# A change to a kernel

A Trainium2 kernel in raw Bass. Each change is traced through the code before it is run; then its result is given, and at the end why.

## The inputs

From the reference program:

~~~python
kernel_name = 'mk_dlrm_tower_d1_rec_r8_4de1dd'
~~~

The reference program's inputs, by name, type and shape:

~~~text
dense_ctx: float32 [1024, 16]
ids: int32 [1024, 39]
tbl_0: float32 [1000, 16]
tbl_1: float32 [125000, 16]
tbl_2: float32 [12500, 16]
tbl_3: float32 [12500, 16]
tbl_4: float32 [125000, 16]
tbl_5: float32 [1250, 16]
tbl_6: float32 [1000, 16]
tbl_7: float32 [12500, 16]
tbl_8: float32 [12500, 16]
tbl_9: float32 [125000, 16]
tbl_10: float32 [125000, 16]
tbl_11: float32 [12500, 16]
tbl_12: float32 [1000, 16]
tbl_13: float32 [1250, 16]
tbl_14: float32 [1000, 16]
tbl_15: float32 [125000, 16]
tbl_16: float32 [125000, 16]
tbl_17: float32 [1250, 16]
tbl_18: float32 [12500, 16]
tbl_19: float32 [12500, 16]
tbl_20: float32 [1250, 16]
tbl_21: float32 [1250, 16]
tbl_22: float32 [1250, 16]
tbl_23: float32 [12500, 16]
tbl_24: float32 [1250, 16]
tbl_25: float32 [125000, 16]
tbl_26: float32 [125000, 16]
tbl_27: float32 [125000, 16]
tbl_28: float32 [12500, 16]
tbl_29: float32 [1250, 16]
tbl_30: float32 [12500, 16]
tbl_31: float32 [125000, 16]
tbl_32: float32 [1000, 16]
tbl_33: float32 [1000, 16]
tbl_34: float32 [1250, 16]
tbl_35: float32 [12500, 16]
tbl_36: float32 [125000, 16]
tbl_37: float32 [125000, 16]
tbl_38: float32 [1000, 16]
W_top1: float32 [272, 512]
b_top1: float32 [512]
W_top2: float32 [512, 256]
b_top2: float32 [256]
W_top3: float32 [256, 1]
L0_rec_W0: float32 [128, 1521]
L0_rec_W1: float32 [128, 4992]
~~~

## The kernel

This version passes the check below.

~~~python
from contextlib import ExitStack
import concourse.bass as bass
from concourse import mybir
F32 = mybir.dt.float32
BF16 = mybir.dt.bfloat16
I32 = mybir.dt.int32
ALU = mybir.AluOpType
ACT = mybir.ActivationFunctionType
P = 128
FIELDS = 39
WIDTH = 16
BATCH = 1024
TILES = BATCH // P
CHUNKS = 4
CB = P // CHUNKS
COLS = WIDTH * CB
BLOCKS = 4
BB = CB // BLOCKS
PARTS = 3
R = 3
GROUPS = 7
PAIRS = R * FIELDS
GROUP_ROWS = [PAIRS] * 6 + [2 * FIELDS]
LEFTS, RIGHTS = 2, 4
ITEMS = LEFTS + RIGHTS
SUM_ORDER = [(0, 0), (0, 4), (1, 1), (1, 5), (2, 2), (2, 6), (3, 3)]
PF = PARTS * FIELDS
J = FIELDS + 1
H = 128
HID1, HID2 = 512, 256
M1, M2 = HID1 // P, HID2 // P
HALF = WIDTH // 2
SMALL = 16
SP = 125
DEPTHS = (8, 10)
BATCHES = ((0, 4), (4, 10), (10, 16))
HOTS = 4
HALF_SMALL = SMALL // 2
C_PICK = 0
C_SPREAD = C_PICK + ITEMS * PAIRS
C_IDENT = C_SPREAD + J
C_MASK = C_IDENT + P
C_ROWS = C_MASK + BB
C_ALL = C_ROWS + sum(DEPTHS)
def build(nc, ids, ids_small, tables, consts, w0a, w0b, w1, dense, wt1, wtd, b1, wt2, b2, wt3, out):
    depth = [t.shape[0] // SP for t in tables[0:SMALL]]
    first_slot = [sum(depth[0:f]) for f in range(SMALL + 1)]
    slots = first_slot[SMALL]
    rows_at = [sum(DEPTHS[0:DEPTHS.index(d)]) for d in depth]
    with ExitStack() as ctx:
        def sb(name, shape, dt=F32):
            return ctx.enter_context(nc.sbuf_tensor(name, shape, dt))
        def pb(name):
            return ctx.enter_context(nc.psum_tensor(name, [P, 512], F32))
        def sem(name):
            return ctx.enter_context(nc.semaphore(name))
        ids_sb = sb("ids_sb", [P, TILES, FIELDS], I32)
        rows_now = sb("rows_now", [P, 2, FIELDS], I32)
        consts_sb = sb("consts_sb", [P, C_ALL])
        consts_bf = sb("consts_bf", [P, C_MASK], BF16)
        emb = sb("emb", [P, 2, FIELDS, WIDTH])
        rest = sb("rest", [P, FIELDS, WIDTH])
        parts = sb("parts", [P, PARTS, FIELDS, WIDTH], BF16)
        cols = sb("cols", [P, P, WIDTH], BF16)
        left = sb("left", [P, LEFTS, COLS])
        pairs = sb("pairs", [P, 2, GROUPS, COLS])
        w0 = sb("w0", [P, GROUPS, H])
        w0_other = sb("w0_other", [P, GROUPS, H])
        w1_sb = sb("w1_sb", [P, FIELDS, H])
        spread_e = sb("spread_e", [P, 2, BLOCKS, J, BB])
        x1_sb = sb("x1_sb", [P, BLOCKS, H])
        gram = sb("gram", [P, J, P])
        z2_sb = sb("z2_sb", [P, P])
        dense_sb = sb("dense_sb", [WIDTH, BATCH])
        wtd_sb = sb("wtd_sb", [WIDTH, HID1])
        dense_part = sb("dense_part", [P, M1, BATCH])
        wt1_sb = sb("wt1_sb", [P, 2, HID1])
        b1_sb = sb("b1_sb", [P, M1])
        wt2_sb = sb("wt2_sb", [P, M1, HID2])
        b2_sb = sb("b2_sb", [P, M2])
        wt3_sb = sb("wt3_sb", [P, M2])
        hid1_sum = sb("hid1_sum", [P, M1, P])
        hid1 = sb("hid1", [P, M1, P])
        hid2 = sb("hid2", [P, M2, P])
        y_sb = sb("y_sb", [1, BATCH])
        F16 = mybir.dt.float16
        gram_flat = gram[:].rearrange("p j b -> p (j b)")
        small_tab = gram_flat[:, 0:slots * WIDTH].rearrange("p (m d) -> p m d", d=WIDTH)
        small_rest = gram_flat[:, slots * WIDTH:2 * slots * WIDTH].rearrange("p (m d) -> p m d", d=WIDTH)
        pairs_flat = pairs[:].rearrange("p u g n -> p (u g n)")
        small_words = slots * PARTS * WIDTH // 2
        small_parts = pairs_flat[:, 0:small_words].bitcast(BF16).rearrange("p (m a d) -> p m a d", a=PARTS, d=WIDTH)
        ids_words = SMALL * P // 2
        ids_f16 = pairs_flat[:, small_words:small_words + ids_words].bitcast(F16).rearrange("p (f b) -> p f b", b=P)
        ids_rep = pairs_flat[:, small_words + ids_words:small_words + 3 * ids_words].bitcast(I32)
        spread_flat = spread_e[:].rearrange("p u q j b -> p (u q j b)")
        rows_words = sum(DEPTHS) * P // 2
        row_numbers = spread_flat[:, 0:rows_words].bitcast(F16).rearrange("p (m b) -> p m b", b=P)
        hot = sb("hot", [P, HOTS, max(DEPTHS), P], BF16)
        pick_ps = [pb("pick_ps0"), pb("pick_ps1")]
        x1_ps = [pb("x1_ps0"), pb("x1_ps1")]
        gram_ps = [pb("gram_ps0"), pb("gram_ps1")]
        spread_ps = pb("spread_ps")
        misc_ps = pb("misc_ps")
        ids_loaded = sem("ids_loaded")
        consts_loaded = sem("consts_loaded")
        ids_rep_loaded = sem("ids_rep_loaded")
        small_loaded = [sem(f"small_loaded{n}") for n in range(len(BATCHES))]
        small_step = sem("small_step")
        small_rested = sem("small_rested")
        hot_done = sem("hot_done")
        hot_used = sem("hot_used")
        small_copied = sem("small_copied")
        dense_loaded = sem("dense_loaded")
        w0_loaded = sem("w0_loaded")
        w1_loaded = sem("w1_loaded")
        mlp_loaded = sem("mlp_loaded")
        constants_ready = sem("constants_ready")
        w0_ready = sem("w0_ready")
        dense_done = sem("dense_done")
        dense_copied = sem("dense_copied")
        rows_ready = sem("rows_ready")
        rows_seen = sem("rows_seen")
        gathered = [sem("gathered0"), sem("gathered1")]
        emb_read = sem("emb_read")
        split_step = sem("split_step")
        split_done = sem("split_done")
        turned = sem("turned")
        cols_copied = sem("cols_copied")
        cols_copied_2 = sem("cols_copied_2")
        picked = sem("picked")
        left_copied = sem("left_copied")
        pairs_done = sem("pairs_done")
        spread_done = sem("spread_done")
        diag_done = sem("diag_done")
        x1_done = sem("x1_done")
        x1_copied = sem("x1_copied")
        gram_done = sem("gram_done")
        gram_copied = sem("gram_copied")
        z2_done = sem("z2_done")
        z2_copied = sem("z2_copied")
        hid1_done = sem("hid1_done")
        hid1_added = sem("hid1_added")
        hid1_ready = sem("hid1_ready")
        hid2_done = sem("hid2_done")
        hid2_ready = sem("hid2_ready")
        score_done = sem("score_done")
        score_copied = sem("score_copied")
        stored = sem("stored")
        block = ctx.enter_context(nc.Block())
        def turned_view(bank):
            return bank[0:PF, :].bitcast(BF16).rearrange("p (d b) -> p b d", b=P)
        @block.sync
        def _(sp):
            sp.dma_start(ids_sb[:], ids).then_inc(ids_loaded, 16)
            sp.dma_start(ids_rep, ids_small.to_broadcast([P, SMALL * P])).then_inc(ids_rep_loaded, 16)
            sp.dma_start(consts_sb[:], consts).then_inc(consts_loaded, 16)
            for n, (lo, hi) in enumerate(BATCHES):
                for f in range(lo, hi):
                    sp.dma_start(small_tab[0:SP, first_slot[f]:first_slot[f + 1], :],
                                 tables[f].rearrange("(p m) d -> p m d", p=SP)).then_inc(small_loaded[n], 16)
                if n == 0:
                    for dst, src in ((dense_sb[:], dense), (wtd_sb[:], wtd), (b1_sb[:], b1)):
                        sp.dma_start(dst, src).then_inc(dense_loaded, 16)
            for dst, src in ((w0[0:PAIRS], w0a), (w0_other[0:PAIRS], w0b)):
                sp.dma_start(dst, src).then_inc(w0_loaded, 16)
            sp.dma_start(w1_sb[:], w1).then_inc(w1_loaded, 16)
            for dst, src in ((wt1_sb[:], wt1), (wt2_sb[:], wt2), (b2_sb[:], b2), (wt3_sb[:], wt3)):
                sp.dma_start(dst, src).then_inc(mlp_loaded, 16)
            sp.wait_ge(score_copied, TILES)
            sp.dma_start(out, y_sb[:]).then_inc(stored, 16)
            sp.wait_ge(stored, 16)
        @block.gpsimd
        def _(pool):
            def gather(k, parity, fields=range(FIELDS)):
                nc.gpsimd.tensor_copy(rows_now[:, parity:parity + 1, :], ids_sb[:, bass.ds(k, 1), :]
                                      ).then_inc(rows_ready, 1)
                pool.wait_ge(rows_ready, k + 1)
                pool.sem_inc(rows_seen, 1)
                for f in fields:
                    pool.indirect_dma_start(
                        out=emb[:, parity, f, :], out_offset=None, in_=tables[f],
                        in_offset=bass.IndirectOffsetOnAxis(ap=rows_now[:, parity, f:f + 1], axis=0),
                    ).then_inc(gathered[parity], 16)
            pool.wait_ge(ids_loaded, 16)
            gather(0, 0, range(SMALL, FIELDS))
            gather(1, 1)
            with pool.Fori(1, TILES // 2) as pair:
                k = 2 * pair
                pool.wait_ge(emb_read, k - 1)
                gather(k, 0)
                pool.wait_ge(emb_read, k)
                gather(k + 1, 1)
        @block.scalar
        def _(act):
            def small_batch_part(n, a):
                lo, hi = (first_slot[f] for f in BATCHES[n])
                if a == 0:
                    act.wait_ge(small_loaded[n], 16 * (BATCHES[n][1] - BATCHES[n][0]))
                else:
                    act.wait_ge(small_rested, 2 * n + 1)
                src = (small_tab, small_rest)[a]
                nc.scalar.copy(small_parts[0:SP, lo:hi, a, :], src[0:SP, lo:hi, :]).then_inc(small_step, 1)
            def copy_small(bank):
                act.wait_ge(hot_used, HALF_SMALL * (bank + 1))
                f = HALF_SMALL * bank
                nc.scalar.copy(parts[:, :, f:f + HALF_SMALL, :],
                               gram_ps[bank][:, 0:HALF_SMALL * PARTS * WIDTH].rearrange(
                                   "p (f a d) -> p a f d", a=PARTS, d=WIDTH)).then_inc(small_copied, 1)
            def copy_dense(steps):
                act.wait_ge(dense_loaded, 48)
                for n in steps:
                    m, half = n // 2, n % 2
                    act.wait_ge(dense_done, n + 1)
                    nc.scalar.activation(dense_part[:, m, half * 512:half * 512 + 512], x1_ps[n % 2][:],
                                         ACT.Identity, bias=b1_sb[:, m:m + 1]).then_inc(dense_copied, 1)
            def copy_cols(k):
                act.wait_ge(turned, 2 * k + 1)
                nc.scalar.copy(cols[0:PF, :, 0:HALF], turned_view(spread_ps)).then_inc(cols_copied, 1)
            def copy_left(c, first=False):
                for a in range(LEFTS):
                    act.wait_ge(picked, ITEMS * c + a + 1)
                    if a == 0 and not first:
                        act.wait_ge(pairs_done, RIGHTS * c)
                    nc.scalar.copy(left[0:PAIRS, a, :], pick_ps[a][0:PAIRS]).then_inc(left_copied, 1)
            def copy_x1(c, first=False):
                act.wait_ge(x1_done, c + 1)
                if not first:
                    act.wait_ge(gram_done, BLOCKS * c)
                return c
            def copy_x1_of(bank, c, first=False):
                copy_x1(c, first)
                nc.scalar.copy(x1_sb[:], x1_ps[bank][:].rearrange("p (q i) -> p q i", i=H)
                               ).then_inc(x1_copied, 1)
            def copy_gram(k, s, q):
                act.wait_ge(gram_done, BLOCKS * (CHUNKS * k + s) + q + 1)
                b = s * CB + q * BB
                nc.scalar.copy(gram[:, :, b:b + BB],
                               gram_ps[q % 2][:, 0:J * BB].rearrange("p (j b) -> p j b", b=BB)
                               ).then_inc(gram_copied, 1)
            def copy_z2(k):
                act.wait_ge(z2_done, k + 1)
                nc.scalar.copy(z2_sb[:], misc_ps[:, 0:P]).then_inc(z2_copied, 1)
            def relu_hid2(k, first=False):
                act.wait_ge(hid2_done, k + 1)
                if not first:
                    act.wait_ge(score_done, k)
                for m in range(M2):
                    nc.scalar.activation(hid2[:, m, :], misc_ps[:, m * P:(m + 1) * P], ACT.Relu,
                                         bias=b2_sb[:, m:m + 1]).then_inc(hid2_ready, 1)
            def copy_score(k):
                act.wait_ge(score_done, k + 1)
                nc.scalar.copy(y_sb[:, bass.ds(k * P, P)], misc_ps[0:1, 0:P]).then_inc(score_copied, 1)
            def tile(k, first=False, second=False, last=False):
                for s in range(CHUNKS):
                    c = CHUNKS * k + s
                    grams = not (first and s == 0)
                    gk, gs = (k - 1, CHUNKS - 1) if s == 0 else (k, s - 1)
                    if grams:
                        copy_x1_of(gs % 2, c - 1, first=first and s == 1)
                    if s == 1 and not first:
                        act.wait_ge(hid1_done, k)
                    if s < 3:
                        copy_left(c + 1)
                        for q in range(BLOCKS) if grams else ():
                            copy_gram(gk, gs, q)
                            if s == 2 and q == 2 and not first:
                                relu_hid2(k - 1, first=second)
                        if s == 0 and not first:
                            copy_z2(k - 1)
                    elif last:
                        for q in range(BLOCKS):
                            copy_gram(gk, gs, q)
                    else:
                        copy_cols(k + 1)
                        copy_gram(gk, gs, 0)
                        copy_left(c + 1)
                        copy_gram(gk, gs, 1)
                        copy_gram(gk, gs, 2)
                        copy_gram(gk, gs, 3)
                    if s == 3 and not first:
                        copy_score(k - 1)
            act.wait_ge(ids_rep_loaded, 16)
            nc.scalar.copy(ids_f16, ids_rep.rearrange("p (f b) -> p f b", b=P)).then_inc(small_step, 1)
            act.wait_ge(consts_loaded, 16)
            nc.scalar.copy(row_numbers, consts_sb[:, C_ROWS:C_ALL, None].to_broadcast([P, sum(DEPTHS), P])
                           ).then_inc(small_step, 1)
            small_batch_part(0, 0)
            small_batch_part(0, 1)
            copy_dense(range(0, 2))
            small_batch_part(1, 0)
            copy_dense(range(2, 4))
            small_batch_part(1, 1)
            small_batch_part(2, 0)
            copy_dense(range(4, 6))
            small_batch_part(2, 1)
            copy_dense(range(6, 8))
            copy_small(0)
            copy_small(1)
            act.wait_ge(constants_ready, 3)
            copy_cols(0)
            copy_left(0, first=True)
            act.wait_ge(mlp_loaded, 64)
            tile(0, first=True)
            tile(1, second=True)
            with act.Fori(2, TILES - 1) as k:
                tile(k)
            tile(TILES - 1, last=True)
            end = TILES - 1
            copy_x1_of((CHUNKS - 1) % 2, CHUNKS * TILES - 1)
            for q in range(BLOCKS):
                copy_gram(end, CHUNKS - 1, q)
            copy_z2(end)
            relu_hid2(end)
            copy_score(end)
        @block.vector
        def _(dve):
            def split(k, parity, first=False):
                at = SMALL if first else 0
                e, rest_e = emb[:, parity, at:, :], rest[:, at:, :]
                part = [parts[:, a, at:, :] for a in range(PARTS)]
                dve.wait_ge(gathered[parity], 8 * FIELDS * (k + 2 - parity) - (16 * SMALL if parity == 0 else 0))
                if not first:
                    dve.wait_ge(turned, 2 * k)
                nc.vector.tensor_copy(part[0], e).then_inc(split_step, 1)
                dve.wait_ge(split_step, 2 * k + 1)
                nc.vector.tensor_tensor(rest_e, e, part[0], ALU.subtract).then_inc(emb_read, 1)
                dve.wait_ge(emb_read, k + 1)
                nc.vector.tensor_copy(part[1], rest_e).then_inc(split_step, 1)
                dve.wait_ge(split_step, 2 * k + 2)
                nc.vector.tensor_tensor(part[2], rest_e, part[1], ALU.subtract).then_inc(split_done, 1)
            def small_rests(n, step):
                lo, hi = (first_slot[f] for f in BATCHES[n])
                rest_n, tab_n = small_rest[0:SP, lo:hi, :], small_tab[0:SP, lo:hi, :]
                part = [small_parts[0:SP, lo:hi, a, :] for a in range(PARTS)]
                dve.wait_ge(small_step, 2 + 2 * n + step + 1)
                if step == 0:
                    dve.wait_ge(small_loaded[n], 16 * (BATCHES[n][1] - BATCHES[n][0]))
                    nc.vector.tensor_tensor(rest_n, tab_n, part[0], ALU.subtract).then_inc(small_rested, 1)
                else:
                    nc.vector.tensor_tensor(part[2], rest_n, part[1], ALU.subtract).then_inc(small_rested, 1)
            def one_hot(f):
                if f >= HOTS:
                    dve.wait_ge(hot_used, f - HOTS + 1)
                nc.vector.tensor_tensor(hot[0:SP, f % HOTS, 0:depth[f], :],
                                        ids_f16[0:SP, f:f + 1, :].to_broadcast([SP, depth[f], P]),
                                        row_numbers[0:SP, rows_at[f]:rows_at[f] + depth[f], :],
                                        ALU.is_equal).then_inc(hot_done, 1)
            def copy_cols(k):
                dve.wait_ge(turned, 2 * k + 2)
                nc.vector.tensor_copy(cols[0:PF, :, HALF:WIDTH], turned_view(misc_ps)).then_inc(cols_copied_2, 1)
            def multiply(c, buf, b):
                dve.wait_ge(picked, ITEMS * c + LEFTS + b + 1)
                n = len(range(b, GROUPS, RIGHTS))
                nc.vector.tensor_tensor(pairs[0:PAIRS, buf, b:GROUPS:RIGHTS, :],
                                        pick_ps[b % 2][0:PAIRS, None, :].to_broadcast([PAIRS, n, COLS]),
                                        left[0:PAIRS, 0:n, :], ALU.mult).then_inc(pairs_done, 1)
            def diagonal(c, buf, first=False):
                dve.wait_ge(spread_done, c + 1)
                if not first:
                    dve.wait_ge(gram_done, BLOCKS * (c - 1))
                e = spread_ps[:, 0:BLOCKS * J].rearrange("p (q j) -> p q j", j=J)
                nc.vector.tensor_tensor(
                    spread_e[:, buf], e[:, :, :, None].to_broadcast([P, BLOCKS, J, BB]),
                    consts_sb[:, None, None, C_MASK:C_ROWS].to_broadcast([P, BLOCKS, J, BB]),
                    ALU.mult).then_inc(diag_done, 1)
            def hidden1(k, first=False):
                dve.wait_ge(hid1_done, k + 1)
                nc.vector.tensor_tensor(hid1_sum[:], misc_ps[:].rearrange("p (m b) -> p m b", b=P),
                                        dense_part[:, :, bass.ds(k * P, P)], ALU.add).then_inc(hid1_added, 1)
                dve.wait_ge(hid1_added, k + 1)
                if not first:
                    dve.wait_ge(hid2_done, k)
                nc.vector.tensor_scalar(hid1[:], hid1_sum[:], 0.0, None, ALU.max).then_inc(hid1_ready, 1)
            def chunk(c, buf, early=False, between=None):
                if not early:
                    dve.wait_ge(x1_done, c - 1)
                dve.wait_ge(left_copied, LEFTS * (c + 1))
                for b in range(RIGHTS):
                    multiply(c, buf, b)
                    if b == 0 and between is not None:
                        between()
            def tile(k, parity, first=False, second=False, last=False):
                for s in range(CHUNKS):
                    if s == 3 and last:
                        break
                    if s == 3:
                        copy_cols(k + 1)
                    mlp = None
                    if s == 1 and not first:
                        def mlp():
                            hidden1(k - 1, first=second)
                    chunk(CHUNKS * k + s + 1, (s + 1) % 2, early=first and s == 0, between=mlp)
                    diagonal(CHUNKS * k + s + 1, (s + 1) % 2, first=first and s == 0)
                    if s == (2 if first or second else 1) and not last:
                        split(k + 1, 1 - parity)
            dve.wait_ge(consts_loaded, 16)
            nc.vector.tensor_copy(consts_bf[:], consts_sb[:, 0:C_MASK]).then_inc(constants_ready, 1)
            nc.vector.memset(cols[96:P], 1.0).then_inc(constants_ready, 2)
            for n, (lo, hi) in enumerate(BATCHES):
                small_rests(n, 0)
                for f in range(lo, lo + 2):
                    one_hot(f)
                small_rests(n, 1)
                for f in range(lo + 2, hi):
                    one_hot(f)
            dve.wait_ge(w0_loaded, 32)
            nc.vector.tensor_tensor(w0[0:PAIRS], w0[0:PAIRS], w0_other[0:PAIRS], ALU.add).then_inc(w0_ready, 1)
            split(0, 0, first=True)
            dve.wait_ge(small_copied, 2)
            copy_cols(0)
            chunk(0, 0, early=True)
            diagonal(0, 0, first=True)
            tile(0, 0, first=True)
            dve.wait_ge(dense_copied, 2 * M1)
            tile(1, 1, second=True)
            with dve.Fori(1, TILES // 2 - 1) as pair:
                k = 2 * pair
                tile(k, 0)
                tile(k + 1, 1)
            tile(TILES - 2, 0)
            tile(TILES - 1, 1, last=True)
            hidden1(TILES - 1)
        @block.tensor
        def _(pe):
            def small_field(f):
                batch = next(n for n, (lo, hi) in enumerate(BATCHES) if lo <= f < hi)
                if f == BATCHES[batch][0]:
                    pe.wait_ge(small_rested, 2 * batch + 2)
                pe.wait_ge(hot_done, f + 1)
                at = f % HALF_SMALL * PARTS * WIDTH
                for m in range(depth[f]):
                    mm = nc.tensor.matmul(gram_ps[f // HALF_SMALL][:, at:at + PARTS * WIDTH],
                                          hot[0:SP, f % HOTS, m, :],
                                          small_parts[0:SP, first_slot[f] + m, :, :].rearrange("p a d -> p (a d)"),
                                          start=(m == 0), stop=(m == depth[f] - 1))
                mm.then_inc(hot_used, 1)
            def dense_products(steps):
                pe.wait_ge(dense_loaded, 48)
                for n in steps:
                    m, half = n // 2, n % 2
                    if n >= 2:
                        pe.wait_ge(dense_copied, n - 1)
                    nc.tensor.matmul(x1_ps[n % 2][:], wtd_sb[:, m * P:(m + 1) * P],
                                     dense_sb[:, half * 512:half * 512 + 512],
                                     start=True, stop=True).then_inc(dense_done, 1)
            def turn(k, half, first=False, used=None):
                if half == 0:
                    pe.wait_ge(split_done, k + 1)
                    if not first:
                        pe.wait_ge(diag_done, CHUNKS * k)
                elif used is not None:
                    pe.wait_ge(hid2_ready, M2 * used)
                out_ps = (spread_ps, misc_ps)[half][0:PF, :].bitcast(BF16)
                for n in range(HALF):
                    mm = nc.tensor.transpose(out_ps[:, n * P:(n + 1) * P],
                                             parts[:, :, :, half * HALF + n].rearrange("p a f -> p (a f)"),
                                             consts_bf[:, C_IDENT:C_IDENT + P])
                mm.then_inc(turned, 1)
            def spread(s, c, first=False):
                if not first:
                    pe.wait_ge(diag_done, c)
                for q in range(BLOCKS):
                    b = s * CB + q * BB
                    mm = nc.tensor.matmul(spread_ps[:, q * J:(q + 1) * J], cols[0:PF + 1, b:b + BB, :].rearrange("p b d -> p (b d)"),
                                          consts_bf[0:PF + 1, C_SPREAD:C_SPREAD + J], start=True, stop=True)
                mm.then_inc(spread_done, 1)
            def pick(k, s, c, m, first=False):
                if m == 0 and s == 0:
                    pe.wait_ge(cols_copied, k + 1)
                    pe.wait_ge(cols_copied_2, k + 1)
                if m < LEFTS:
                    if not first:
                        pe.wait_ge(pairs_done, RIGHTS * c + m - 1)
                elif m < 2 * LEFTS:
                    pe.wait_ge(left_copied, LEFTS * c + m - 1)
                else:
                    pe.wait_ge(pairs_done, RIGHTS * c + m - 3)
                at = C_PICK + m * PAIRS
                nc.tensor.matmul(pick_ps[m % 2][0:PAIRS, :], consts_bf[0:PF, at:at + PAIRS],
                                 cols[0:PF, s * CB:(s + 1) * CB, :], start=True, stop=True).then_inc(picked, 1)
            def sum_pairs(c, buf, step, early=False):
                b, g = SUM_ORDER[step]
                if g < RIGHTS:
                    pe.wait_ge(pairs_done, RIGHTS * c + b + 1)
                if step == 0 and not early:
                    pe.wait_ge(x1_copied, c - 1)
                n = GROUP_ROWS[g]
                for q in range(BLOCKS):
                    mm = nc.tensor.matmul(x1_ps[buf][:, q * H:(q + 1) * H],
                                          pairs[0:n, buf, g, q * P:(q + 1) * P], w0[0:n, g, :],
                                          start=(step == 0 and q == 0), stop=(step == GROUPS - 1),
                                          skip_group_check=True)
                if step == GROUPS - 1:
                    mm.then_inc(x1_done, 1)
            def gram_block(c, buf, q, early=False):
                if q == 0:
                    pe.wait_ge(x1_copied, c + 1)
                    pe.wait_ge(diag_done, c + 1)
                if not (early and q < 2):
                    pe.wait_ge(gram_copied, BLOCKS * c + q - 1)
                nc.tensor.matmul(gram_ps[q % 2][:, 0:J * BB], x1_sb[:, q, :],
                                 spread_e[:, buf, q].rearrange("p j b -> p (j b)"),
                                 start=True, stop=True).then_inc(gram_done, 1)
            def second_layer(k, first=False):
                if not first:
                    pe.wait_ge(score_copied, k)
                pe.wait_ge(gram_copied, CHUNKS * BLOCKS * (k + 1))
                for j in range(FIELDS):
                    mm = nc.tensor.matmul(misc_ps[:, 0:P], w1_sb[:, j, :], gram[:, j, :],
                                          start=(j == 0), stop=(j == FIELDS - 1))
                mm.then_inc(z2_done, 1)
            def mlp1(k):
                pe.wait_ge(z2_copied, k + 1)
                for m in range(M1):
                    at = misc_ps[:, m * P:(m + 1) * P]
                    nc.tensor.matmul(at, wt1_sb[:, 0, m * P:(m + 1) * P], gram[:, FIELDS, :], start=True, stop=False)
                    mm = nc.tensor.matmul(at, wt1_sb[:, 1, m * P:(m + 1) * P], z2_sb[:], start=False, stop=True)
                mm.then_inc(hid1_done, 1)
            def mlp2(k):
                pe.wait_ge(hid1_ready, k + 1)
                for m in range(M2):
                    for n in range(M1):
                        mm = nc.tensor.matmul(misc_ps[:, m * P:(m + 1) * P], wt2_sb[:, n, m * P:(m + 1) * P],
                                              hid1[:, n, :], start=(n == 0), stop=(n == M1 - 1))
                mm.then_inc(hid2_done, 1)
            def mlp3(k):
                pe.wait_ge(hid2_ready, M2 * (k + 1))
                for n in range(M2):
                    mm = nc.tensor.matmul(misc_ps[0:1, 0:P], wt3_sb[:, n:n + 1], hid2[:, n, :],
                                          start=(n == 0), stop=(n == M2 - 1))
                mm.then_inc(score_done, 1)
            early_picks = {0: (0, 1), 1: (2, 3), 2: (4,), 3: (5,)}
            late_picks = {2: (0, 1), 3: (2, 3), 4: (4,), 5: (5,)}
            picks = [early_picks] * (CHUNKS - 1) + [late_picks]
            def tile(k, first=False, second=False, last=False):
                for s in range(CHUNKS):
                    c = CHUNKS * k + s
                    buf, nbuf = s % 2, (s + 1) % 2
                    nk, ns = (k + 1, 0) if s == CHUNKS - 1 else (k, s + 1)
                    grams = not (first and s == 0)
                    prepare = not (last and s == CHUNKS - 1)
                    for g in range(GROUPS):
                        sum_pairs(c, buf, g, early=first and s < 2)
                        if s == CHUNKS - 1 and prepare and g < 2:
                            turn(nk, g, used=None if first else k)
                        if grams and 1 <= g <= BLOCKS:
                            gram_block(c - 1, nbuf, g - 1, early=first and s == 1)
                        if prepare and g in picks[s]:
                            for m in picks[s][g]:
                                pick(nk, ns, c + 1, m)
                        if prepare and g == 3:
                            spread(ns, c + 1)
                        if not first:
                            if s == 1 and g == 0:
                                mlp1(k - 1)
                            if s == 2 and g == 2:
                                mlp2(k - 1)
                            if s == 3 and g == 4:
                                mlp3(k - 1)
                    if not first and s == 0:
                        second_layer(k - 1, first=second)
            dense_products(range(0, 4))
            for f in range(0, 10):
                small_field(f)
            dense_products(range(4, 8))
            for f in range(10, SMALL):
                small_field(f)
            pe.wait_ge(small_copied, 2)
            pe.wait_ge(constants_ready, 3)
            pe.wait_ge(dense_copied, 2 * M1)
            turn(0, 0, first=True)
            turn(0, 1)
            for m in range(ITEMS):
                pick(0, 0, 0, m, first=True)
            spread(0, 0, first=True)
            pe.wait_ge(w0_ready, 1)
            tile(0, first=True)
            pe.wait_ge(w1_loaded, 16)
            pe.wait_ge(mlp_loaded, 64)
            tile(1, second=True)
            with pe.Fori(2, TILES - 1) as k:
                tile(k)
            tile(TILES - 1, last=True)
            end = TILES - 1
            for q in range(BLOCKS):
                gram_block(CHUNKS * TILES - 1, (CHUNKS - 1) % 2, q)
            second_layer(end)
            mlp1(end)
            mlp2(end)
            mlp3(end)
def constants():
    import numpy as np
    c = np.zeros((P, C_ALL), np.float32)
    for part in range(PARTS):
        for r in range(R):
            for k in range(FIELDS):
                at = C_PICK + r * FIELDS + k
                for a in range(LEFTS):
                    c[part * FIELDS + (k - r - R * RIGHTS * a) % FIELDS, at + a * PAIRS] = 1
                for b in range(RIGHTS):
                    c[part * FIELDS + (k + R * b) % FIELDS, at + (LEFTS + b) * PAIRS] = 1
        for j in range(FIELDS):
            c[part * FIELDS + j, C_SPREAD + j] = 1
    c[PF, C_SPREAD + FIELDS] = 1
    c[:, C_IDENT:C_IDENT + P] = np.eye(P)
    for p in range(P):
        c[p, C_MASK + p // WIDTH] = 1
    at = C_ROWS
    for depth in DEPTHS:
        c[0:SP, at:at + depth] = np.arange(SP * depth).reshape(SP, depth)
        at += depth
    return c
def pair_fields():
    import numpy as np
    r = np.arange(PAIRS) // FIELDS
    k = np.arange(PAIRS) % FIELDS
    g = np.arange(GROUPS)[:, None]
    return (k - r - R * RIGHTS * (g // RIGHTS)) % FIELDS, (k + R * (g % RIGHTS)) % FIELDS
def kernel(**inputs):
    import numpy as np
    import concourse.bacc as bacc
    from concourse.bass_utils import run_bass_kernel_spmd
    x = {n: np.asarray(a) for n, a in inputs.items()}
    order = sorted(range(FIELDS), key=lambda f: x[f"tbl_{f}"].shape[0])
    lf, rt = pair_fields()
    used = np.arange(PAIRS)[None, :] < np.array(GROUP_ROWS)[:, None]
    w = x["L0_rec_W0"].reshape(H, FIELDS, FIELDS)[:, order][:, :, order]
    ids = x["ids"][:, order]
    w0a = np.where(used[:, :, None], w[:, lf, rt].transpose(1, 2, 0), np.float32(0)).transpose(1, 0, 2)
    w0b = np.where((used & (lf != rt))[:, :, None], w[:, rt, lf].transpose(1, 2, 0), np.float32(0)).transpose(1, 0, 2)
    arrays = {
        "ids": ids.reshape(TILES, P, FIELDS).transpose(1, 0, 2),
        "ids_small": ids[0:P, 0:SMALL].T.reshape(1, SMALL * P),
        **{f"tbl_{f}": x[f"tbl_{f}"] for f in range(FIELDS)},
        "consts": constants(),
        "w0a": w0a,
        "w0b": w0b,
        "w1": x["L0_rec_W1"].reshape(H, H, FIELDS)[:, :, order].transpose(1, 2, 0),
        "dense": x["dense_ctx"].T,
        "wt1": x["W_top1"][0:2 * H].reshape(2, H, HID1).transpose(1, 0, 2),
        "wtd": x["W_top1"][2 * H:],
        "b1": x["b_top1"].reshape(M1, P).T,
        "wt2": x["W_top2"].reshape(M1, P, HID2).transpose(1, 0, 2),
        "b2": x["b_top2"].reshape(M2, P).T,
        "wt3": x["W_top3"].reshape(M2, P).T,
    }
    nc = bacc.Bacc("TRN2", target_bir_lowering=False, num_devices=1)
    aps = {}
    for name, a in arrays.items():
        arrays[name] = np.ascontiguousarray(a)
        aps[name] = nc.dram_tensor(f"{name}_dram", a.shape, mybir.dt.from_np(a.dtype), kind="ExternalInput").ap()
    out = nc.dram_tensor("y_dram", (1, BATCH), F32, kind="ExternalOutput").ap()
    build(nc, aps["ids"], aps["ids_small"], [aps[f"tbl_{f}"] for f in order],
          *[aps[n] for n in ("consts", "w0a", "w0b", "w1", "dense", "wt1", "wtd", "b1", "wt2", "b2", "wt3")], out)
    r = run_bass_kernel_spmd(nc, [{f"{n}_dram": a for n, a in arrays.items()}], core_ids=[0])
    return r.results[0]["y_dram"].reshape(BATCH, 1)
~~~

## The check

Each version is built for the chip and then run in the instruction-level simulator with its race detector on. The run must end, and the outputs must be finite and agree with the reference within bounds. A version can fail by a data race, a semaphore race, a deadlock, NaN or inf, wrong values, a read of memory that it has not written, or a refusal by the build. The simulator fills memory that was never written with NaN and refuses most reads of bytes that still belong to an earlier tile.

## Change 1, to the kernel above

~~~diff
--- before.py
+++ after.py
@@ -17,13 +17,11 @@
 BLOCKS = 4
 BB = CB // BLOCKS
 PARTS = 3
-R = 3
-GROUPS = 7
-PAIRS = R * FIELDS
-GROUP_ROWS = [PAIRS] * 6 + [2 * FIELDS]
-LEFTS, RIGHTS = 2, 4
-ITEMS = LEFTS + RIGHTS
-SUM_ORDER = [(0, 0), (0, 4), (1, 1), (1, 5), (2, 2), (2, 6), (3, 3)]
+ITEMS = 4
+LEFTS = 3
+MEMBERS = [(0, 0), (0, 1), (0, 2), (1, 2), (0, 3), (1, 3), (2, 3)]
+GROUPS = len(MEMBERS)
+FIRST_GROUP = [[right for _, right in MEMBERS].index(m) for m in range(ITEMS)]
 PF = PARTS * FIELDS
 J = FIELDS + 1
 H = 128
@@ -37,7 +35,7 @@
 HOTS = 4
 HALF_SMALL = SMALL // 2
 C_PICK = 0
-C_SPREAD = C_PICK + ITEMS * PAIRS
+C_SPREAD = C_PICK + ITEMS * P
 C_IDENT = C_SPREAD + J
 C_MASK = C_IDENT + P
 C_ROWS = C_MASK + BB
@@ -162,7 +160,7 @@
                 if n == 0:
                     for dst, src in ((dense_sb[:], dense), (wtd_sb[:], wtd), (b1_sb[:], b1)):
                         sp.dma_start(dst, src).then_inc(dense_loaded, 16)
-            for dst, src in ((w0[0:PAIRS], w0a), (w0_other[0:PAIRS], w0b)):
+            for dst, src in ((w0[:], w0a), (w0_other[:], w0b)):
                 sp.dma_start(dst, src).then_inc(w0_loaded, 16)
             sp.dma_start(w1_sb[:], w1).then_inc(w1_loaded, 16)
             for dst, src in ((wt1_sb[:], wt1), (wt2_sb[:], wt2), (b2_sb[:], b2), (wt3_sb[:], wt3)):
@@ -217,12 +215,12 @@
             def copy_cols(k):
                 act.wait_ge(turned, 2 * k + 1)
                 nc.scalar.copy(cols[0:PF, :, 0:HALF], turned_view(spread_ps)).then_inc(cols_copied, 1)
-            def copy_left(c, first=False):
-                for a in range(LEFTS):
+            def copy_left(c, which, first=False):
+                for a in which:
                     act.wait_ge(picked, ITEMS * c + a + 1)
                     if a == 0 and not first:
-                        act.wait_ge(pairs_done, RIGHTS * c)
-                    nc.scalar.copy(left[0:PAIRS, a, :], pick_ps[a][0:PAIRS]).then_inc(left_copied, 1)
+                        act.wait_ge(pairs_done, ITEMS * c)
+                    nc.scalar.copy(left[:, a, :], pick_ps[a % 2][:]).then_inc(left_copied, 1)
             def copy_x1(c, first=False):
                 act.wait_ge(x1_done, c + 1)
                 if not first:
@@ -261,9 +259,12 @@
                     if s == 1 and not first:
                         act.wait_ge(hid1_done, k)
                     if s < 3:
-                        copy_left(c + 1)
-                        for q in range(BLOCKS) if grams else ():
-                            copy_gram(gk, gs, q)
+                        copy_left(c + 1, (0, 1))
+                        for q in range(BLOCKS):
+                            if q == 2:
+                                copy_left(c + 1, (2,))
+                            if grams:
+                                copy_gram(gk, gs, q)
                             if s == 2 and q == 2 and not first:
                                 relu_hid2(k - 1, first=second)
                         if s == 0 and not first:
@@ -274,10 +275,10 @@
                     else:
                         copy_cols(k + 1)
                         copy_gram(gk, gs, 0)
-                        copy_left(c + 1)
-                        copy_gram(gk, gs, 1)
-                        copy_gram(gk, gs, 2)
-                        copy_gram(gk, gs, 3)
+                        copy_left(c + 1, (0, 1))
+                        for q in range(1, BLOCKS):
+                            copy_gram(gk, gs, q)
+                        copy_left(c + 1, (2,))
                     if s == 3 and not first:
                         copy_score(k - 1)
             act.wait_ge(ids_rep_loaded, 16)
@@ -292,14 +293,13 @@
             copy_dense(range(2, 4))
             small_batch_part(1, 1)
             small_batch_part(2, 0)
-            copy_dense(range(4, 6))
             small_batch_part(2, 1)
-            copy_dense(range(6, 8))
+            copy_dense(range(4, 8))
             copy_small(0)
             copy_small(1)
             act.wait_ge(constants_ready, 3)
             copy_cols(0)
-            copy_left(0, first=True)
+            copy_left(0, range(LEFTS), first=True)
             act.wait_ge(mlp_loaded, 64)
             tile(0, first=True)
             tile(1, second=True)
@@ -349,12 +349,14 @@
             def copy_cols(k):
                 dve.wait_ge(turned, 2 * k + 2)
                 nc.vector.tensor_copy(cols[0:PF, :, HALF:WIDTH], turned_view(misc_ps)).then_inc(cols_copied_2, 1)
-            def multiply(c, buf, b):
-                dve.wait_ge(picked, ITEMS * c + LEFTS + b + 1)
-                n = len(range(b, GROUPS, RIGHTS))
-                nc.vector.tensor_tensor(pairs[0:PAIRS, buf, b:GROUPS:RIGHTS, :],
-                                        pick_ps[b % 2][0:PAIRS, None, :].to_broadcast([PAIRS, n, COLS]),
-                                        left[0:PAIRS, 0:n, :], ALU.mult).then_inc(pairs_done, 1)
+            def multiply(c, buf, m):
+                dve.wait_ge(picked, ITEMS * c + m + 1)
+                n = max(m, 1)
+                dve.wait_ge(left_copied, LEFTS * c + n)
+                at = FIRST_GROUP[m]
+                nc.vector.tensor_tensor(pairs[:, buf, at:at + n, :],
+                                        pick_ps[m % 2][:, None, :].to_broadcast([P, n, COLS]),
+                                        left[:, 0:n, :], ALU.mult).then_inc(pairs_done, 1)
             def diagonal(c, buf, first=False):
                 dve.wait_ge(spread_done, c + 1)
                 if not first:
@@ -375,10 +377,9 @@
             def chunk(c, buf, early=False, between=None):
                 if not early:
                     dve.wait_ge(x1_done, c - 1)
-                dve.wait_ge(left_copied, LEFTS * (c + 1))
-                for b in range(RIGHTS):
-                    multiply(c, buf, b)
-                    if b == 0 and between is not None:
+                for m in range(ITEMS):
+                    multiply(c, buf, m)
+                    if m == 1 and between is not None:
                         between()
             def tile(k, parity, first=False, second=False, last=False):
                 for s in range(CHUNKS):
@@ -394,9 +395,9 @@
                     diagonal(CHUNKS * k + s + 1, (s + 1) % 2, first=first and s == 0)
                     if s == (2 if first or second else 1) and not last:
                         split(k + 1, 1 - parity)
+            nc.vector.memset(cols[96:P], 1.0).then_inc(constants_ready, 2)
             dve.wait_ge(consts_loaded, 16)
             nc.vector.tensor_copy(consts_bf[:], consts_sb[:, 0:C_MASK]).then_inc(constants_ready, 1)
-            nc.vector.memset(cols[96:P], 1.0).then_inc(constants_ready, 2)
             for n, (lo, hi) in enumerate(BATCHES):
                 small_rests(n, 0)
                 for f in range(lo, lo + 2):
@@ -404,9 +405,9 @@
                 small_rests(n, 1)
                 for f in range(lo + 2, hi):
                     one_hot(f)
+            split(0, 0, first=True)
             dve.wait_ge(w0_loaded, 32)
-            nc.vector.tensor_tensor(w0[0:PAIRS], w0[0:PAIRS], w0_other[0:PAIRS], ALU.add).then_inc(w0_ready, 1)
-            split(0, 0, first=True)
+            nc.vector.tensor_tensor(w0[:], w0[:], w0_other[:], ALU.add).then_inc(w0_ready, 1)
             dve.wait_ge(small_copied, 2)
             copy_cols(0)
             chunk(0, 0, early=True)
@@ -469,29 +470,27 @@
                 if m == 0 and s == 0:
                     pe.wait_ge(cols_copied, k + 1)
                     pe.wait_ge(cols_copied_2, k + 1)
-                if m < LEFTS:
-                    if not first:
-                        pe.wait_ge(pairs_done, RIGHTS * c + m - 1)
-                elif m < 2 * LEFTS:
+                if m < 2 and not first:
+                    pe.wait_ge(pairs_done, ITEMS * c + m - 1)
+                    if m == 0:
+                        pe.wait_ge(left_copied, LEFTS * c)
+                elif m >= 2:
+                    pe.wait_ge(pairs_done, ITEMS * c + m - 1)
                     pe.wait_ge(left_copied, LEFTS * c + m - 1)
-                else:
-                    pe.wait_ge(pairs_done, RIGHTS * c + m - 3)
-                at = C_PICK + m * PAIRS
-                nc.tensor.matmul(pick_ps[m % 2][0:PAIRS, :], consts_bf[0:PF, at:at + PAIRS],
+                at = C_PICK + m * P
+                nc.tensor.matmul(pick_ps[m % 2][:], consts_bf[0:PF, at:at + P],
                                  cols[0:PF, s * CB:(s + 1) * CB, :], start=True, stop=True).then_inc(picked, 1)
-            def sum_pairs(c, buf, step, early=False):
-                b, g = SUM_ORDER[step]
-                if g < RIGHTS:
-                    pe.wait_ge(pairs_done, RIGHTS * c + b + 1)
-                if step == 0 and not early:
+            def sum_pairs(c, buf, g, early=False):
+                if g in FIRST_GROUP:
+                    pe.wait_ge(pairs_done, ITEMS * c + FIRST_GROUP.index(g) + 1)
+                if g == 0 and not early:
                     pe.wait_ge(x1_copied, c - 1)
-                n = GROUP_ROWS[g]
                 for q in range(BLOCKS):
                     mm = nc.tensor.matmul(x1_ps[buf][:, q * H:(q + 1) * H],
-                                          pairs[0:n, buf, g, q * P:(q + 1) * P], w0[0:n, g, :],
-                                          start=(step == 0 and q == 0), stop=(step == GROUPS - 1),
+                                          pairs[:, buf, g, q * P:(q + 1) * P], w0[:, g, :],
+                                          start=(g == 0 and q == 0), stop=(g == GROUPS - 1),
                                           skip_group_check=True)
-                if step == GROUPS - 1:
+                if g == GROUPS - 1:
                     mm.then_inc(x1_done, 1)
             def gram_block(c, buf, q, early=False):
                 if q == 0:
@@ -530,8 +529,8 @@
                     mm = nc.tensor.matmul(misc_ps[0:1, 0:P], wt3_sb[:, n:n + 1], hid2[:, n, :],
                                           start=(n == 0), stop=(n == M2 - 1))
                 mm.then_inc(score_done, 1)
-            early_picks = {0: (0, 1), 1: (2, 3), 2: (4,), 3: (5,)}
-            late_picks = {2: (0, 1), 3: (2, 3), 4: (4,), 5: (5,)}
+            early_picks = {0: (0, 1), 2: (2,), 3: (3,)}
+            late_picks = {2: (0, 1), 4: (2,), 5: (3,)}
             picks = [early_picks] * (CHUNKS - 1) + [late_picks]
             def tile(k, first=False, second=False, last=False):
                 for s in range(CHUNKS):
@@ -563,9 +562,9 @@
             dense_products(range(0, 4))
             for f in range(0, 10):
                 small_field(f)
-            dense_products(range(4, 8))
             for f in range(10, SMALL):
                 small_field(f)
+            dense_products(range(4, 8))
             pe.wait_ge(small_copied, 2)
             pe.wait_ge(constants_ready, 3)
             pe.wait_ge(dense_copied, 2 * M1)
@@ -589,17 +588,28 @@
             mlp1(end)
             mlp2(end)
             mlp3(end)
+def quads():
+    n = FIELDS - 3
+    u = [n, n + 1, n + 2]
+    sets = []
+    for t in range(n):
+        sets.append((t, (t + 2) % n, (t + 10) % n, (t + 17) % n))
+        sets.append((t, (t + 3) % n, (t + 14) % n, (t + 23) % n))
+        sets.append((u[t % 3], t, (t + 1) % n, (t + 5) % n))
+    for t in range(6):
+        for six in ((0, 6, 12, 18), (0, 6, 24, 30), (12, 18, 24, 30)):
+            sets.append(tuple(t + x for x in six))
+    sets.append((u[0], u[1], u[2], 0))
+    sets.append(sets[0])
+    assert len(sets) == P
+    return sets
 def constants():
     import numpy as np
     c = np.zeros((P, C_ALL), np.float32)
     for part in range(PARTS):
-        for r in range(R):
-            for k in range(FIELDS):
-                at = C_PICK + r * FIELDS + k
-                for a in range(LEFTS):
-                    c[part * FIELDS + (k - r - R * RIGHTS * a) % FIELDS, at + a * PAIRS] = 1
-                for b in range(RIGHTS):
-                    c[part * FIELDS + (k + R * b) % FIELDS, at + (LEFTS + b) * PAIRS] = 1
+        for row, fields in enumerate(quads()):
+            for m, f in enumerate(fields):
+                c[part * FIELDS + f, C_PICK + m * P + row] = 1
         for j in range(FIELDS):
             c[part * FIELDS + j, C_SPREAD + j] = 1
     c[PF, C_SPREAD + FIELDS] = 1
@@ -613,18 +623,26 @@
     return c
 def pair_fields():
     import numpy as np
-    r = np.arange(PAIRS) // FIELDS
-    k = np.arange(PAIRS) % FIELDS
-    g = np.arange(GROUPS)[:, None]
-    return (k - r - R * RIGHTS * (g // RIGHTS)) % FIELDS, (k + R * (g % RIGHTS)) % FIELDS
+    q = np.array(quads())
+    left = np.stack([q[:, a] for a, _ in MEMBERS])
+    right = np.stack([q[:, b] for _, b in MEMBERS])
+    used = np.zeros(left.shape, bool)
+    seen = set()
+    for g, (a, b) in enumerate(MEMBERS):
+        for row in range(P):
+            pair = frozenset((left[g, row], right[g, row]))
+            if (len(pair) == 1) == (a == b) and pair not in seen:
+                used[g, row] = True
+                seen.add(pair)
+    assert len(seen) == FIELDS * (FIELDS + 1) // 2
+    return left, right, used
 def kernel(**inputs):
     import numpy as np
     import concourse.bacc as bacc
     from concourse.bass_utils import run_bass_kernel_spmd
     x = {n: np.asarray(a) for n, a in inputs.items()}
     order = sorted(range(FIELDS), key=lambda f: x[f"tbl_{f}"].shape[0])
-    lf, rt = pair_fields()
-    used = np.arange(PAIRS)[None, :] < np.array(GROUP_ROWS)[:, None]
+    lf, rt, used = pair_fields()
     w = x["L0_rec_W0"].reshape(H, FIELDS, FIELDS)[:, order][:, :, order]
     ids = x["ids"][:, order]
     w0a = np.where(used[:, :, None], w[:, lf, rt].transpose(1, 2, 0), np.float32(0)).transpose(1, 0, 2)
~~~

### Trace

1. The hunks, in order.
 - Constants: `R`, `RIGHTS`, `PAIRS`, `SUM_ORDER` go. `ITEMS = 4`, `LEFTS = 3`, `MEMBERS`, `FIRST_GROUP` come; `C_SPREAD` becomes 512.
 - sync: `w0`, `w0_other` load all 128 partitions.
 - scalar: `copy_left(c, which)` reads `pick_ps[a % 2]` for a = 0, 1, 2 and its calls are re-spaced among `copy_gram`; `copy_dense` 4 and 5 move later.
 - vector: `multiply` takes m = 0..3 and waits per item on `left_copied`; `between` runs after m = 1; the `cols` memset moves first; `split(0, 0)` moves ahead of the `w0` add.
 - tensor: new waits in `pick`, `sum_pairs` in plain group order, new pick schedules, `dense_products(4..7)` after all small fields.
 - host: `quads()`, selection constants, `pair_fields()` with `used`.

2. Does `quads()` cover every pair, or does its assert stop the build? n = 36. The first family has differences 2, 10, 17, 8, 15, 7; the second 3, 14, 13, 11, 16, 9; the third 1, 5, 4. Missing are 6, 12 and 18. The t < 6 sets treat each residue class mod 6 as six points with blocks {0,1,2,3}, {0,1,4,5}, {2,3,4,5}, which hold all 15 pairs. `u[t % 3]` meets t, t+1, t+5, so every residue mod 3 reaches each u. `(u[0], u[1], u[2], 0)` closes the u pairs. First members run over 0..35 and the three u's, giving 39 self pairs. 741 + 39 = 780, and 108 + 18 + 2 = 128 sets: both asserts hold.

3. Is the arithmetic right? `FIRST_GROUP` from rights [0,1,2,2,3,3,3] is [0,1,2,4]. `multiply` m = 2 fills groups 2, 3 with left 0, 1; m = 3 fills 4..6 with left 0..2; these match `MEMBERS`. Unused rows get zero weight through `used`, and `lf != rt` keeps the diagonal single. `w[:, lf, rt].transpose(1, 2, 0)` is [7, 128, 128], then [128, 7, 128], the shape of `w0`. Values agree.

4. Is anything uninitialised in rows 117..127? `pick` now has 128 output rows, `left[:]` and `pairs[:]` are written whole, and both weight DMAs cover all partitions. Row 117 of `cols` still comes from the memset of 96:128, which precedes both `copy_cols` through `constants_ready >= 3`. The two increments, 2 and 1, reach 3 only together, so their swap is harmless.

5. Space: `left` grows by 2048 bytes, the constants shrink by 760 + 380. The printed tensors sum to about 166,500 bytes a partition, far below 208 KiB. Scratch views inside `pairs` need at most 3840 + 3072 words of 7168 with 160 slots.

6. Do `pairs` writes hit `small_parts` still in use? `chunk(0, 0)` follows `dve.wait_ge(small_copied, 2)`, and `copy_small` waits on `hot_used` 8 and 16, so the matmuls reading it are finished. The moved `split(0, 0, first=True)` writes only fields from 16 on, while `copy_small` writes 0..15: disjoint.

7. Can the startup reorder hang? PE: dense 0..3, fields 0..15, dense 4..7. Dense 2 and 3 need `dense_copied` 1, 2 from ACT's first calls. ACT issues all six small part copies before `copy_dense(range(4, 8))`, so the fields never wait on a dense copy. Dense 4 needs 3 and has 4. DVE's `split(0)` depends only on gathers. PE then asks `dense_copied` 8, which ACT delivers. No cycle.

8. Is each pick bank free when overwritten? For chunk c:
 - m = 0 waits `pairs_done` 4c-1 (item 2 of c-1) and `left_copied` 3c (left 2 of c-1): both bank 0 readers.
 - m = 1 waits 4c: item 3 of c-1, the last bank 1 reader.
 - m = 2 waits 4c+1 and 3c+1: item 0 and left 0.
 - m = 3 waits 4c+2 and 3c+2: item 1 and left 1.

 At c = 0 with `first`, m = 0, 1 skip and m = 2, 3 wait 1 and 2. `left` is rewritten only after `pairs_done` 4c. At c = 5 the same reads as 19, 15, 20, 21/16, 22/17. Every write is ordered.

9. Does the steady loop deadlock? Stage s = 0..2: PE issues picks 0, 1 after g0, gram q0, gram q1, pick 2, gram q2, pick 3, spread, gram q3. ACT runs left 0, 1, gram 0, 1, left 2, gram 2, 3. Gram q2 needs gram 0 copied, which follows left 1, whose pick is already issued; left 2 needs pick 2, issued ahead of gram q2. At s = 1 ACT waits `hid1_done` before left 0; `mlp1` follows picks 0, 1, whose waits (4(c+1), 3(c+1)) belong to the preceding chunk, and DVE has passed item 1 when `hidden1` starts. At s = 2 `mlp2` needs `hid1_ready` from that earlier chunk, and ACT's relu falls after gram 2. Progress holds.

10. Stage s = 3: turns at g0, g1, picks 0, 1 at g2, pick 2 at g4, pick 3 at g5. ACT: cols, gram 0, left 0, 1, gram 1..3, left 2, score. Gram q3 at g4 precedes pick 2, so pick 2 never holds gram 3. `mlp3` at g4 overwrites `misc_ps` after pick 0 has waited `cols_copied_2`. The last tile skips preparation on all three engines.

11. Do two engines read a bank together? `multiply` m = 1 waits only `left_copied` 3c+1, so it may read `pick_ps[1]` beside ACT's left 1; m = 2 waits 3c+2 and may read `pick_ps[0]` beside left 2. No printed line orders these reads. The Trainium skill's PSUM page says that on the chip a ScalarE read beside a VectorE read of one bank and quadrant also raises a collision. The check, however, is a simulator with a race detector; neither read changes data. Whether it counts read against read is not shown. This remains the one open risk.

12. Do x1 sums survive the new order? `start` is set only at g = 0, q = 0, clearing the bank's bits; the other three q columns overwrite at g = 0 and all accumulate afterwards. `FIRST_GROUP.index(g) + 1` waits items 1, 2, 3, 4 at g = 0, 1, 2, 4, each covering the groups written. `x1_done` falls on g = 6.

13. Weighing: arithmetic, coverage, space, startup and pipeline close. The riskiest access is the shared read of `pick_ps[m % 2]` by ACT and DVE; against later writes it is closed by `pe.wait_ge(pairs_done, ITEMS * c + m - 1)` with the `left_copied` waits, but the two reads themselves are unordered. The forecast is a pass, with a bank conflict as the likeliest failure.

Verdict before the run: it passes the check (chance of passing: 64 in 100).

### Result

The version failed with a data race.

~~~text
PsumBankConflict: PSUM bank conflict (core 0): DVE READ(pick_ps1) and the earlier Activation READ(pick_ps1) both use PSUM bank 1, partitions 0-31, and nothing orders them: the earlier instruction is Activation instruction #21 and engine DVE is only synchronized with Activation instructions through #20.
Prior Instruction I-595 : ACT TensorCopy wait:S[picked]>=2 out=[dt.float32@left_set+512:[[1536, 128], [1, 512]]] in=[dt.float32@pick_ps1_set:[[512, 128], [1, 512]]]  update:S[left_copied]++1
Current Instruction I-1080 : DVE TensorTensor wait:S[left_copied]>=1 out=[dt.float32@pairs_set+512:[[7168, 128], [1, 512]]] in=[dt.float32@pick_ps1_set:[[512, 128], [1, 512]], dt.float32@left_set:[[1536, 128], [1, 512]]] op=AluOpType.mult  update:S[pairs_done]++1
  Fi
~~~

## Trying a fix

Step 11 found this fault. The DVE read is `multiply` m = 1 of chunk 0, waiting `left_copied` 1; the Activation read is left 1 from `pick_ps1`, which supplies increment 2. `n = max(m, 1)` sets it off. Item 2 has the same slip. Each item needs its bank's left copy awaited.

~~~diff
--- before.py
+++ after.py
@@ -353,5 +353,5 @@
                 dve.wait_ge(picked, ITEMS * c + m + 1)
                 n = max(m, 1)
-                dve.wait_ge(left_copied, LEFTS * c + n)
+                dve.wait_ge(left_copied, LEFTS * c + min(m + 1, LEFTS))
                 at = FIRST_GROUP[m]
                 nc.vector.tensor_tensor(pairs[:, buf, at:at + n, :],
~~~

Items 0 to 3 now wait for 1, 2, 3, 3 left copies, so items 1 and 2 follow the ScalarE read of their bank, and no wait is weaker than before. The new risk is a cycle: left 2 needs pick 2, which needs only item 0 and left 0; at s = 3 it also follows gram 3, issued before pick 2. Neither needs items 1 or 2 of that chunk, so no cycle appears. A fault hidden behind this one remains possible. Chance of passing: 88 in 100.

The patched version passed the check.

The run confirms that one changed wait clears the conflict and that nothing else fails the check; the patched version was not run on a chip. The patch cures both pairs and gives up the overlap of items 1 and 2 with their bank's left copy. The forecast's "needs only item 0 and left 0" names pick 2's own waits: program order adds more, such as grams 0 and 1 ahead of left 2 at s = 0..2.

## Why change 1 failed

The rule stands in the Trainium skill's PSUM page: a ScalarE read and a VectorE read of one bank and quadrant collide, and the check counts them too. Before the change, `dve.wait_ge(left_copied, LEFTS * (c + 1))` stood ahead of every multiply. On a chip an overlap raises `PSUM_COLLISION` and mostly gives wrong data; how often these would overlap is not run.

The trace in hindsight. Step 11 had both unordered pairs and did not follow them to a failure. It said "neither read changes data" and "Whether it counts read against read is not shown". The first is true of the bank's contents but is no defence: by the very page it cited, colliding readers on a chip mostly get wrong data. The second was true of the printed check, which lists a data race without saying whether two reads count as one, but an open question was no ground for a pass when the cited page counts reads against reads. An unordered pair, certain from the wait values, should have decided the verdict.

Step 13 repeats the error by forecasting a pass. Step 8's "Every write is ordered" is right but covers only overwriting, not two readers. Step 7's "the fields never wait on a dense copy" holds only for copies 4..7: on ACT `small_batch_part(1, 0)` follows `copy_dense(range(0, 2))`, so later fields do wait on the first dense copies; PE issues dense 0..3 before any field, so "No cycle" stands. The pick waits of step 8 stand too: the patched version keeps them and passes.

To carry over. When a change splits one wait for all copies into a wait per item, check for each PSUM bank and quadrant that ScalarE and VectorE reads are ordered against each other too, since the needed count is the copy that reads the same bank, not only the copies whose results are used.
